# Conditioned linear layer and causal attention, each with a residual

A Trainium2 kernel in raw Bass, and a series of changes to it. Each change is traced through the code, then its result is given.

The kernel handles 64 sequences in 8 groups of 8, with a prologue, a first section, a `Fori` of steady sections and a last section on every engine, and an epilogue on all but GpSimd. The tensor engine fills the two banks of `work` in the fixed order of a fill list, and the counters `full[b]` and `emptied[b]` pass each bank to the scalar or vector engine and back. Scores go through `score`, `prob`, `pT`, `probT` and `av` chunk by chunk, four chunks of four heads per group. The vector engine masks, takes row maxima and row sums, GpSimd shifts and normalises, and the scalar engine applies the exponential and copies PSUM out. Semaphores such as `scored`, `masked`, `pT_copied`, `av_full` and `attn_done` carry one running count over all groups, and the sync engine loads the next group while it stores the previous one.

## The reference

~~~python
import numpy as np
import jax
import jax.numpy as jnp
def _softmax(x, axis=-1):
    return jax.nn.softmax(x, axis=axis)
def _gelu(x):
    return jax.nn.gelu(x, approximate=True)
def _silu(x):
    return jax.nn.silu(x)
def _sigmoid(x):
    return jax.nn.sigmoid(x)
def _layernorm(x, axis=-1, eps=1e-05):
    m = jnp.mean(x, axis=axis, keepdims=True)
    v = jnp.var(x, axis=axis, keepdims=True)
    return (x - m) / jnp.sqrt(v + eps)
def _scatter_add(tgt, idx, src, axis=0):
    return tgt.at[idx].add(src)
def _segment_sum(src, seg, n):
    return jax.ops.segment_sum(src, seg, n)
kernel_name = 'mk_cond_resid_d2_seqx_r4_7fd898'
def setup_inputs(seed: int=0):
    np.random.seed(seed)
    _w = jnp.asarray
    def _rec_inputs():
        import jax
        import jax.numpy as jnp
        _rk = jax.random.key(seed)
        x = -7.109e-05 + 0.9999 * jax.random.normal(jax.random.fold_in(_rk, 1), (64, 64, 512), jnp.float32)
        _lenS = 64 - jax.random.randint(jax.random.fold_in(_rk, 7), (64,), 0, max(1, 64 // 4) + 1, jnp.int32)
        _lenS2 = 64 - jax.random.randint(jax.random.fold_in(_rk, 8), (64,), 0, max(1, 64 // 4) + 1, jnp.int32)
        itok_B_1_198 = jax.random.randint(jax.random.fold_in(_rk, 11), (64,), 1, 199, jnp.int32)
        cond_1 = jax.random.uniform(jax.random.fold_in(_rk, 12), (64, 1), jnp.float32, 0.0, 1.37214)
        return (x, itok_B_1_198, cond_1)
    x, itok_B_1_198, cond_1 = _rec_inputs()
    def _L0_cond_setup():
        import jax, jax.numpy as jnp
        import numpy as np
        B, C, T = (128, 64, 512)
        S, D = (200, 64)
        key = jax.random.key(seed)
        k1, k2, k3 = jax.random.split(key, 3)
        x = jax.random.normal(k1, (B, C, T), dtype=jnp.float32)
        conditions = jax.random.randint(k2, (B,), 0, S, dtype=jnp.int64)
        weights = jax.random.normal(k3, (S, C, D), dtype=jnp.float32) / jnp.sqrt(jnp.float32(C))
        return {'x': x, 'conditions': conditions, 'weights': weights}
    _L0_cond_all = _L0_cond_setup()
    _L0_cond_in = {k: v for k, v in _L0_cond_all.items() if k in ('weights',)}
    del _L0_cond_all
    def _L1_cond_setup():
        import jax, jax.numpy as jnp
        import numpy as np
        B, S, D_MODEL, NHEAD = (4, 512, 512, 16)
        HEAD_DIM = D_MODEL // NHEAD
        key = jax.random.key(seed)
        ks = jax.random.split(key, 6)
        scale = 1.0 / np.sqrt(D_MODEL)
        return {'hidden_states': jax.random.normal(ks[0], (B, S, D_MODEL), dtype=jnp.float32), 'attention_precision': jax.random.uniform(ks[1], (B, 1, 1), dtype=jnp.float32, minval=0.5, maxval=2.0), 'Wq': jax.random.normal(ks[2], (D_MODEL, D_MODEL), dtype=jnp.float32) * scale, 'Wk': jax.random.normal(ks[3], (D_MODEL, D_MODEL), dtype=jnp.float32) * scale, 'Wv': jax.random.normal(ks[4], (D_MODEL, D_MODEL), dtype=jnp.float32) * scale, 'Wo': jax.random.normal(ks[5], (D_MODEL, D_MODEL), dtype=jnp.float32) * scale}
    _L1_cond_all = _L1_cond_setup()
    _L1_cond_in = {k: v for k, v in _L1_cond_all.items() if k in ('Wq', 'Wk', 'Wv', 'Wo')}
    del _L1_cond_all
    return {'x': x, 'itok_B_1_198': itok_B_1_198, 'cond_1': cond_1, 'L0_cond_weights': _L0_cond_in['weights'], 'L1_cond_Wq': _L1_cond_in['Wq'], 'L1_cond_Wk': _L1_cond_in['Wk'], 'L1_cond_Wv': _L1_cond_in['Wv'], 'L1_cond_Wo': _L1_cond_in['Wo']}
def reference(x, itok_B_1_198, cond_1, L0_cond_weights, L1_cond_Wq, L1_cond_Wk, L1_cond_Wv, L1_cond_Wo):
    import jax
    import jax.numpy as jnp
    def _L0_cond_ref(x, conditions, weights):
        import jax, jax.numpy as jnp
        import numpy as np
        B, C, T = (128, 64, 512)
        S, D = (200, 64)
        w = weights[conditions]
        return jnp.einsum('bct,bcd->bdt', x, w)
    def _L1_cond_ref(hidden_states, attention_precision, Wq, Wk, Wv, Wo):
        import jax, jax.numpy as jnp
        import numpy as np
        B, S, D_MODEL, NHEAD = (4, 512, 512, 16)
        HEAD_DIM = D_MODEL // NHEAD
        b, s, _ = hidden_states.shape
        def proj(x, W):
            y = jnp.einsum('bsd,ed->bse', x, W)
            return y.reshape(b, s, NHEAD, HEAD_DIM).transpose(0, 2, 1, 3)
        q = proj(hidden_states, Wq)
        k = proj(hidden_states, Wk)
        v = proj(hidden_states, Wv)
        beta = jnp.minimum(attention_precision, 4.0)[:, None]
        q = q * beta
        scores = jnp.einsum('bhqd,bhkd->bhqk', q, k) / np.sqrt(HEAD_DIM)
        causal = jnp.tril(jnp.ones((s, s), dtype=bool))
        scores = jnp.where(causal, scores, jnp.finfo(scores.dtype).min)
        attn = jax.nn.softmax(scores, axis=-1)
        out = jnp.einsum('bhqk,bhkd->bhqd', attn, v)
        out = out.transpose(0, 2, 1, 3).reshape(b, s, D_MODEL)
        return jnp.einsum('bsd,ed->bse', out, Wo)
    x = x + _L0_cond_ref(x, itok_B_1_198, L0_cond_weights)
    x = x + _L1_cond_ref(x, cond_1[:, None, :], L1_cond_Wq, L1_cond_Wk, L1_cond_Wv, L1_cond_Wo)
    return x
_drawn_inputs = setup_inputs
def setup_inputs(seed=0):
    import zlib
    import numpy as np
    out = dict(_drawn_inputs(seed))
    spreads = {}
    factors = {}
    for name, (base, spread) in spreads.items():
        noise = np.random.default_rng([zlib.crc32(name.encode()), seed]).standard_normal(out[name].shape)
        drawn = base * np.exp(spread * noise) if base else spread * noise
        out[name] = jnp.asarray(drawn.astype(out[name].dtype))
    for name, factor in factors.items():
        out[name] = (out[name] * factor).astype(out[name].dtype)
    return out
~~~

## The kernel

This version passes the check below.

~~~python
from contextlib import ExitStack
import concourse.bass as bass
from concourse import mybir
P = 128
F32 = mybir.dt.float32
F32R = mybir.dt.float32r
I32 = mybir.dt.int32
ALU = mybir.AluOpType
ACT = mybir.ActivationFunctionType
AX_X = mybir.AxisListType.X
MASKED = -3.0e38
BETA_MAX = 4.0
def cond_attention_kernel(nc, x, cond_index, precision, cond_w, wq, wk, wv, wo, out):
    B, S, D = x.shape
    NCOND = cond_w.shape[0]
    HD = 32
    HALF = P // 2
    C = D // P
    R = P // HD
    PAIRS = 4
    GB = 2 * PAIRS
    TOK = GB * S
    G = B // GB
    SLOTS = R * GB // 2
    INV_SQRT = float(HD) ** -0.5
    assert S == HALF and TOK == 512 and D == 512 and G >= 3
    PROLOGUE = ([f"wq{j}" for j in range(C)] + [f"wk{j}" for j in range(C)] + [f"l{p}" for p in range(PAIRS)]
                + [f"t{p}" for p in range(PAIRS)] + [f"wv{j}" for j in range(C)] + [f"wo{j}" for j in range(C)])
    TAIL = ["o0", "o1", "l0", "o2", "l1", "t0", "o3", "P0", "l2", "t1", "A0", "l3", "t2", "P1", "t3", "A1"]
    STEADY = ["q0", "k0", "q1", "k1", "q2", "k2", "q3", "k3", "v0", "v1", "v2", "v3"] + [s for s in TAIL if s[0] in "olt"]
    FIRST = [f for f in STEADY if f[0] != "o"]
    LAST = [f for f in STEADY if f[0] not in "lt"]
    EPILOGUE = [f"o{p}" for p in range(PAIRS)]
    class Section:
        def __init__(self, fills, base, g, first=False, last=False):
            self.at = {f: n for n, f in enumerate(fills)}
            self.base, self.g, self.first, self.last = base, g, first, last
        def bank(self, f):
            return self.at[f] % 2
        def before(self, f):
            return self.base + self.at[f] // 2
    n_pro, n_first, n_steady = len(PROLOGUE) // 2, len(FIRST) // 2, len(STEADY) // 2
    n_last = len(LAST) // 2
    prologue = Section(PROLOGUE, 0, None)
    section_first = Section(FIRST, n_pro, 0, first=True)
    def steady(g):
        return Section(STEADY, g * n_steady + (n_pro + n_first - n_steady), g)
    section_last = Section(LAST, (G - 1) * n_steady + (n_pro + n_first - n_steady), G - 1, last=True)
    epilogue = Section(EPILOGUE, section_last.base + n_last, G)
    x_v = x.rearrange("(g p b) s d -> g (b s) p d", p=PAIRS, b=2)
    out_v = out.rearrange("(g p b) s d -> g p (b s) d", p=PAIRS, b=2)
    idx_v = cond_index.rearrange("(o b) -> o b", o=1)
    w_chunks = {k: w.rearrange("(c p) d -> p c d", p=P) for k, w in (("wq", wq), ("wk", wk), ("wv", wv), ("wo", wo))}
    WEIGHTS = ("wq", "wk", "wv", "wo")
    with ExitStack() as ctx:
        def sb(name, shape, dt=F32):
            return ctx.enter_context(nc.sbuf_tensor(name, shape, dt))
        def psum(name, shape):
            return ctx.enter_context(nc.psum_tensor(name, shape, F32))
        def sem(name):
            return ctx.enter_context(nc.semaphore(name))
        x_sb = sb("x_sb", [P, PAIRS, D])
        x1 = sb("x1", [P, PAIRS, D])
        xres = sb("xres", [P, PAIRS, D])
        y = sb("y", [P, PAIRS, D])
        x1T_h = sb("x1T_h", [P, C, TOK], F32R)
        x1T_l = sb("x1T_l", [P, C, TOK], F32R)
        wT_h = {k: sb(k + "T_h", [P, C, D], F32R) for k in WEIGHTS}
        wT_l = {k: sb(k + "T_l", [P, C, D], F32R) for k in WEIGHTS}
        QT = sb("QT", [P, C, TOK])
        KT = sb("KT", [P, C, TOK])
        V = sb("V", [P, PAIRS, D])
        prob = sb("prob", [P, C, SLOTS, S])
        probT = sb("probT", [P, R // 2, 2, PAIRS // 2, 2, S])
        attnT_h = sb("attnT_h", [P, C, TOK], F32R)
        attnT_l = sb("attnT_l", [P, C, TOK], F32R)
        wblk = sb("wblk", [P, PAIRS, P])
        ident = sb("ident", [P, P])
        tri = sb("tri", [P, P])
        mask = sb("mask", [P, S])
        idx = sb("idx", [1, B], I32)
        beta = sb("beta", [P, B])
        rowmax = sb("rowmax", [P, C, SLOTS])
        rowsum = sb("rowsum", [P, C, SLOTS])
        rowinv = sb("rowinv", [P, C, SLOTS])
        raw = {"wq": prob[:, 0:2].rearrange("p a s k -> p (a s k)").rearrange("p (c d) -> p c d", c=C),
               "wk": prob[:, 2:4].rearrange("p a s k -> p (a s k)").rearrange("p (c d) -> p c d", c=C),
               "wv": y[:, :, :], "wo": xres[:, :, :]}
        work = psum("work", [P, 2, 512])
        score = psum("score", [P, 2, 512])
        pT = psum("pT", [P, 2, 512])
        av = psum("av", [P, 2, 512])
        full = [sem(f"full{b}") for b in range(2)]
        emptied = [sem(f"emptied{b}") for b in range(2)]
        high_done = sem("high_done")
        raw_loaded = {k: sem(k + "_loaded") for k in WEIGHTS}
        idx_loaded = sem("idx_loaded")
        beta_loaded = sem("beta_loaded")
        x_loaded = sem("x_loaded")
        w_loaded = sem("w_loaded")
        beta_ready = sem("beta_ready")
        ident_zero = sem("ident_zero")
        ident_ready = sem("ident_ready")
        tri_zero = sem("tri_zero")
        tri_ready = sem("tri_ready")
        wblk_zero = sem("wblk_zero")
        mask_ready = sem("mask_ready")
        kept = sem("kept")
        scored = sem("scored")
        masked = sem("masked")
        maxed = sem("maxed")
        shifted = sem("shifted")
        exped = sem("exped")
        summed = sem("summed")
        inverted = sem("inverted")
        normed = sem("normed")
        pT_full = sem("pT_full")
        pT_copied = sem("pT_copied")
        attending = sem("attending")
        av_full = sem("av_full")
        attn_high = sem("attn_high")
        attn_done = sem("attn_done")
        stored = sem("stored")
        block = ctx.enter_context(nc.Block())
        def wait(eng, s, value):
            if isinstance(value, int) and value <= 0:
                return
            eng.wait_ge(s, value)
        def wait_full(eng, sec, f):
            wait(eng, full[sec.bank(f)], sec.before(f) + 1)
        def wait_emptied(eng, sec, f):
            wait(eng, emptied[sec.bank(f)], sec.before(f) + 1)
        @block.sync
        def _(sp):
            def load_group(g, n):
                sp.dma_start(x_sb[:, :, :], x_v[bass.ds(g, 1)].rearrange("o q p d -> (o q) p d")
                             ).then_inc(x_loaded, 16)
                for b in range(GB):
                    p, b2 = b // 2, b % 2
                    s = sp.value_load(idx[0:1, bass.ds(g * GB + b, 1)], min_val=0, max_val=NCOND - 1)
                    sp.dma_start(wblk[b2 * HALF:(b2 + 1) * HALF, p, b2 * HALF:(b2 + 1) * HALF],
                                 cond_w[bass.ds(s, 1)].rearrange("o c d -> (o c) d")).then_inc(w_loaded, 16)
            def store_group(sec, g):
                for p in range(PAIRS):
                    wait_emptied(sp, sec, f"o{p}")
                    sp.dma_start(out_v[bass.ds(g, 1), p].rearrange("o q d -> (o q) d"), y[:, p, :]
                                 ).then_inc(stored, 16)
            sp.dma_start(idx[:, :], idx_v).then_inc(idx_loaded, 16)
            sp.wait_ge(idx_loaded, 16)
            sp.wait_ge(wblk_zero, 1)
            load_group(0, 0)
            def section(sec, previous_l3):
                g = sec.g
                if not sec.last:
                    wait_emptied(sp, previous_l3, "l3")
                    load_group(g + 1, g + 1)
                if not sec.first:
                    store_group(sec, g - 1)
            section(section_first, prologue)
            wait_emptied(sp, section_first, "l3")
            load_group(2, 2)
            store_group(steady(1), 0)
            with sp.Fori(2, G - 1) as g:
                section(steady(g), steady(g - 1))
            section(section_last, None)
            store_group(epilogue, G - 1)
            sp.wait_ge(stored, 16 * PAIRS * G)
        @block.gpsimd
        def _(pool):
            nc.gpsimd.memset(wblk[:, :, :], 0.0).then_inc(wblk_zero, 1)
            nc.gpsimd.memset(ident[:, :], 0.0).then_inc(ident_zero, 1)
            pool.wait_ge(ident_zero, 1)
            nc.gpsimd.affine_select(out=ident[:, :], in_=ident[:, :], compare_op=ALU.not_equal, fill=1.0, base=0,
                                    pattern=[[-1, P]], channel_multiplier=1).then_inc(ident_ready, 1)
            nc.gpsimd.memset(tri[:, :], 0.0).then_inc(tri_zero, 1)
            pool.wait_ge(tri_zero, 1)
            nc.gpsimd.affine_select(out=tri[:, :], in_=tri[:, :], compare_op=ALU.is_ge, fill=MASKED, base=0,
                                    pattern=[[-1, P]], channel_multiplier=1).then_inc(tri_ready, 1)
            def broadcast(t, c):
                return t[:, c, :].unsqueeze(2).to_broadcast([P, SLOTS, S])
            def shift(g, c):
                wait(pool, maxed, g * C + c + 1)
                nc.gpsimd.tensor_tensor(prob[:, c], prob[:, c], broadcast(rowmax, c), ALU.subtract
                                        ).then_inc(shifted, 1)
            def normalise(g, c):
                wait(pool, inverted, g * C + c + 1)
                nc.gpsimd.tensor_tensor(prob[:, c], prob[:, c], broadcast(rowinv, c), ALU.mult
                                        ).then_inc(normed, 1)
            def section(sec):
                for c in range(C):
                    shift(sec.g, c)
                    normalise(sec.g, c)
            section(section_first)
            with pool.Fori(1, G - 1) as g:
                section(steady(g))
            section(section_last)
        @block.scalar
        def _(act):
            act.dma_start(raw["wq"], w_chunks["wq"]).then_inc(raw_loaded["wq"], 16)
            act.dma_start(raw["wk"], w_chunks["wk"]).then_inc(raw_loaded["wk"], 16)
            act.dma_start(beta[:, :], precision.rearrange("b o -> o b").to_broadcast([P, B])).then_inc(beta_loaded, 16)
            act.dma_start(raw["wv"], w_chunks["wv"]).then_inc(raw_loaded["wv"], 16)
            act.dma_start(raw["wo"], w_chunks["wo"]).then_inc(raw_loaded["wo"], 16)
            def copy(o, i):
                return nc.scalar.activation(o, i, ACT.Copy)
            def weight_high(k, j):
                f = f"{k}{j}"
                wait_full(act, prologue, f)
                copy(wT_h[k][:, j, :], work[:, prologue.bank(f), :]).then_inc(high_done, 1)
            def x1T_high(sec, p):
                f = f"t{p}"
                wait_full(act, sec, f)
                copy(x1T_h[:, :, p * P:(p + 1) * P],
                     work[:, sec.bank(f), :].rearrange("q (c t) -> q c t", c=C)).then_inc(high_done, 1)
            def empty_to(sec, f, dst):
                wait_full(act, sec, f)
                copy(dst, work[:, sec.bank(f), :]).then_inc(emptied[sec.bank(f)], 1)
            def k_copy(sec, c):
                empty_to(sec, f"k{c}", KT[:, c, :])
            def v_copy(sec, p):
                empty_to(sec, f"v{p}", V[:, p, :])
            def exp(g, c):
                wait(act, shifted, g * C + c + 1)
                nc.scalar.activation(prob[:, c], prob[:, c], ACT.Exp, scale=INV_SQRT).then_inc(exped, 1)
            def pT_copy(g, c):
                wait(act, pT_full, g * C + c + 1)
                copy(probT[:].rearrange("q a b c d e -> q (a b c d e)"), pT[:].rearrange("q a b -> q (a b)")
                     ).then_inc(pT_copied, 1)
            def attn_hi(g, c):
                wait(act, av_full, g * C + c + 1)
                copy(attnT_h[:, c, :].rearrange("q (p b s) -> q b p s", p=PAIRS, b=2),
                     av[:, :, 0:TOK // 2].rearrange("q b (p s) -> q b p s", p=PAIRS)).then_inc(attn_high, 1)
            def keep(sec, p):
                if not sec.first:
                    wait_emptied(act, sec, f"o{p}")
                elif p == 0:
                    for f in ("l3", "l2", f"wo{C - 1}", f"wo{C - 2}"):
                        wait_emptied(act, prologue, f)
                copy(xres[:, p, :], x1[:, p, :]).then_inc(kept, 1)
            def section(sec):
                g = sec.g
                if not sec.first:
                    pT_copy(g - 1, 2)
                k_copy(sec, 0)
                if not sec.first:
                    attn_hi(g - 1, 2)
                    pT_copy(g - 1, 3)
                k_copy(sec, 1)
                exp(g, 0)
                if not sec.first:
                    attn_hi(g - 1, 3)
                k_copy(sec, 2)
                exp(g, 1)
                k_copy(sec, 3)
                v_copy(sec, 0)
                exp(g, 2)
                v_copy(sec, 1)
                v_copy(sec, 2)
                exp(g, 3)
                v_copy(sec, 3)
                for kind, n in TAIL:
                    n = int(n)
                    if kind == "o":
                        keep(sec, n)
                    if kind == "t" and not sec.last:
                        x1T_high(sec, n)
                    if kind == "P":
                        pT_copy(g, n)
                    if kind == "A":
                        attn_hi(g, n)
            for j in range(C):
                weight_high("wq", j)
            for j in range(C):
                weight_high("wk", j)
            for p in range(PAIRS):
                x1T_high(prologue, p)
            for j in range(C):
                weight_high("wv", j)
            for j in range(C):
                weight_high("wo", j)
            section(section_first)
            with act.Fori(1, G - 1) as g:
                section(steady(g))
            section(section_last)
            for c in (2, 3):
                pT_copy(G - 1, c)
                attn_hi(G - 1, c)
        @block.vector
        def _(dve):
            high_per_group = PAIRS
            high_weights = 4 * C
            def weight_low(k, j):
                f = f"{k}{j}"
                n = {"wq": 0, "wk": C, "wv": 2 * C + PAIRS, "wo": 3 * C + PAIRS}[k] + j
                wait(dve, high_done, n + 1)
                nc.vector.tensor_tensor(wT_l[k][:, j, :], work[:, prologue.bank(f), :],
                                        wT_h[k][:, j, :].bitcast(F32), ALU.subtract
                                        ).then_inc(emptied[prologue.bank(f)], 1)
            def x1_add(sec, p):
                f = f"l{p}"
                if sec is prologue:
                    wait(dve, x_loaded, 16)
                else:
                    wait(dve, kept, sec.g * PAIRS + p + 1)
                wait_full(dve, sec, f)
                nc.vector.tensor_tensor(x1[:, p, :], work[:, sec.bank(f), :], x_sb[:, p, :], ALU.add
                                        ).then_inc(emptied[sec.bank(f)], 1)
            def x1T_low(sec, p, g_next):
                f = f"t{p}"
                n = 2 * C + p if sec is prologue else g_next * high_per_group + high_weights + p
                wait(dve, high_done, n + 1)
                nc.vector.tensor_tensor(x1T_l[:, :, p * P:(p + 1) * P],
                                        work[:, sec.bank(f), :].rearrange("q (c t) -> q c t", c=C),
                                        x1T_h[:, :, p * P:(p + 1) * P].bitcast(F32), ALU.subtract
                                        ).then_inc(emptied[sec.bank(f)], 1)
            def q_scale(sec, c):
                f = f"q{c}"
                wait_full(dve, sec, f)
                nc.vector.tensor_tensor(QT[:, c, :].rearrange("q (b s) -> q b s", b=GB),
                                        work[:, sec.bank(f), :].rearrange("q (b s) -> q b s", b=GB),
                                        beta[:, bass.ds(sec.g * GB, GB)].unsqueeze(2).to_broadcast([P, GB, S]),
                                        ALU.mult).then_inc(emptied[sec.bank(f)], 1)
            def mask_scores(g, c):
                wait(dve, scored, (g * C + c) * 2 + 2)
                nc.vector.tensor_tensor(prob[:, c], score[:].rearrange("q a (n k) -> q (a n) k", k=S),
                                        mask[:, :].unsqueeze(1).to_broadcast([P, SLOTS, S]), ALU.add
                                        ).then_inc(masked, 1)
            def max_rows(g, c):
                wait(dve, masked, g * C + c + 1)
                nc.vector.reduce_max(rowmax[:, c, :], prob[:, c], AX_X).then_inc(maxed, 1)
            def sum_rows(g, c):
                wait(dve, exped, g * C + c + 1)
                nc.vector.reduce_sum(rowsum[:, c, :], prob[:, c], AX_X).then_inc(summed, 1)
                wait(dve, summed, g * C + c + 1)
                nc.vector.reciprocal(rowinv[:, c, :], rowsum[:, c, :]).then_inc(inverted, 1)
            def attn_lo(g, c):
                wait(dve, attn_high, g * C + c + 1)
                nc.vector.tensor_tensor(attnT_l[:, c, :].rearrange("q (p b s) -> q b p s", p=PAIRS, b=2),
                                        av[:, :, 0:TOK // 2].rearrange("q b (p s) -> q b p s", p=PAIRS),
                                        attnT_h[:, c, :].bitcast(F32).rearrange("q (p b s) -> q b p s",
                                                                                p=PAIRS, b=2),
                                        ALU.subtract).then_inc(attn_done, 1)
            def residual(sec, p):
                f = f"o{p}"
                if p == 0:
                    wait(dve, stored, (sec.g - 1) * 16 * PAIRS)
                wait_full(dve, sec, f)
                nc.vector.tensor_tensor(y[:, p, :], work[:, sec.bank(f), :], xres[:, p, :], ALU.add
                                        ).then_inc(emptied[sec.bank(f)], 1)
            def section(sec):
                g = sec.g
                q_scale(sec, 0)
                if not sec.first:
                    attn_lo(g - 1, 2)
                q_scale(sec, 1)
                mask_scores(g, 0)
                max_rows(g, 0)
                if not sec.first:
                    attn_lo(g - 1, 3)
                sum_rows(g, 0)
                q_scale(sec, 2)
                mask_scores(g, 1)
                max_rows(g, 1)
                q_scale(sec, 3)
                sum_rows(g, 1)
                mask_scores(g, 2)
                max_rows(g, 2)
                sum_rows(g, 2)
                mask_scores(g, 3)
                max_rows(g, 3)
                sum_rows(g, 3)
                for kind, n in TAIL:
                    n = int(n)
                    if kind == "o" and not sec.first:
                        residual(sec, n)
                    if kind == "l" and not sec.last:
                        x1_add(sec, n)
                    if kind == "t" and not sec.last:
                        x1T_low(sec, n, g + 1)
                    if kind == "A":
                        attn_lo(g, n)
            dve.wait_ge(tri_ready, 1)
            nc.vector.tensor_copy(mask[0:HALF, :], tri[0:HALF, 0:HALF]).then_inc(mask_ready, 1)
            nc.vector.tensor_copy(mask[HALF:P, :], tri[HALF:P, HALF:P]).then_inc(mask_ready, 1)
            dve.wait_ge(beta_loaded, 16)
            nc.vector.tensor_scalar(beta[:, :], beta[:, :], BETA_MAX, None, ALU.min).then_inc(beta_ready, 1)
            for j in range(C):
                weight_low("wq", j)
            for j in range(C):
                weight_low("wk", j)
            for p in range(PAIRS):
                x1_add(prologue, p)
            for p in range(PAIRS):
                x1T_low(prologue, p, 0)
            for j in range(C):
                weight_low("wv", j)
            for j in range(C):
                weight_low("wo", j)
            dve.wait_ge(mask_ready, 2)
            dve.wait_ge(beta_ready, 1)
            section(section_first)
            with dve.Fori(1, G - 1) as g:
                section(steady(g))
            section(section_last)
            for c in (2, 3):
                attn_lo(G - 1, c)
            for p in range(PAIRS):
                residual(epilogue, p)
        @block.tensor
        def _(pe):
            def start_fill(sec, f):
                wait(pe, emptied[sec.bank(f)], sec.before(f))
                return work[:, sec.bank(f), :]
            def transpose_weight(k, j):
                f = f"{k}{j}"
                if j == 0:
                    pe.wait_ge(raw_loaded[k], 16)
                bank = start_fill(prologue, f)
                for c in range(C):
                    last = nc.tensor.transpose(bank[:, c * P:(c + 1) * P], raw[k][:, c, j * P:(j + 1) * P], ident[:, :])
                last.then_inc(full[prologue.bank(f)], 1)
            def first_layer(sec, p, g_next):
                f = f"l{p}"
                if p == 0:
                    wait(pe, x_loaded, (g_next + 1) * 16)
                    wait(pe, w_loaded, (g_next + 1) * (16 * GB))
                bank = start_fill(sec, f)
                nc.tensor.matmul(bank, wblk[:, p, :], x_sb[:, p, :], start=True, stop=True
                                 ).then_inc(full[sec.bank(f)], 1)
            def transpose_x1(sec, p):
                f = f"t{p}"
                bank = start_fill(sec, f)
                wait_emptied(pe, sec, f"l{p}")
                for c in range(C):
                    last = nc.tensor.transpose(bank[:, c * P:(c + 1) * P], x1[:, p, c * P:(c + 1) * P], ident[:, :])
                last.then_inc(full[sec.bank(f)], 1)
            def product(sec, f, left, right):
                bank = start_fill(sec, f)
                n = 0
                for c in range(C):
                    for a, b in ((1, 0), (0, 1), (0, 0)):
                        last = nc.tensor.matmul(bank, left[a](c), right[b](c), start=(n == 0), stop=(n == 3 * C - 1))
                        n += 1
                last.then_inc(full[sec.bank(f)], 1)
            def project_T(sec, kind, c):
                if kind == "q" and c == 0:
                    for b in range(2):
                        wait(pe, emptied[b], sec.base)
                k = "w" + kind
                product(sec, f"{kind}{c}", [lambda j: wT_h[k][:, j, c * P:(c + 1) * P],
                                            lambda j: wT_l[k][:, j, c * P:(c + 1) * P]],
                        [lambda j: x1T_h[:, j, :], lambda j: x1T_l[:, j, :]])
            def project_v(sec, p):
                product(sec, f"v{p}", [lambda j: x1T_h[:, j, p * P:(p + 1) * P],
                                       lambda j: x1T_l[:, j, p * P:(p + 1) * P]],
                        [lambda j: wT_h["wv"][:, j, :], lambda j: wT_l["wv"][:, j, :]])
            def project_out(sec, p):
                if p == 0:
                    wait(pe, attn_done, sec.g * C)
                product(sec, f"o{p}", [lambda j: attnT_h[:, j, p * P:(p + 1) * P],
                                       lambda j: attnT_l[:, j, p * P:(p + 1) * P]],
                        [lambda j: wT_h["wo"][:, j, :], lambda j: wT_l["wo"][:, j, :]])
            def scores(sec, c, i):
                if i == 0:
                    for kind in "qk":
                        wait_emptied(pe, sec, f"{kind}{c}")
                    wait(pe, masked, sec.g * C + c)
                else:
                    wait(pe, scored, (sec.g * C + c) * 2 + 1)
                for p in range(PAIRS):
                    for b2 in range(2):
                        for j in range(2):
                            r, b, x2 = 2 * j + i, 2 * p + b2, p % 2
                            slot = (i * 2 + p // 2) * 2 + b2
                            last = nc.tensor.matmul(
                                score[x2 * HALF:(x2 + 1) * HALF, j, slot * S:(slot + 1) * S],
                                QT[r * HD:(r + 1) * HD, c, b * S:(b + 1) * S],
                                KT[r * HD:(r + 1) * HD, c, b * S:(b + 1) * S], start=True, stop=True)
                last.then_inc(scored, 1)
            def transpose_prob(g, c):
                wait(pe, normed, g * C + c + 1)
                wait(pe, pT_copied, g * C + c)
                for n in range(SLOTS // 2):
                    last = nc.tensor.transpose(pT[:, n // 4, (n % 4) * P:(n % 4 + 1) * P],
                                               prob[:, c, 2 * n:2 * n + 2, :].rearrange("q a k -> q (a k)"),
                                               ident[:, :])
                last.then_inc(pT_full, 1)
            def attend(g, c):
                wait(pe, attn_done, g * C + c)
                pe.wait_ge(pT_copied, g * C + c + 1).then_inc(attending, 1)
                for p in range(PAIRS):
                    for r in range(R):
                        for b2 in range(2):
                            h = c * R + r
                            last = nc.tensor.matmul(
                                av[r * HD:(r + 1) * HD, b2, p * S:(p + 1) * S],
                                V[b2 * HALF:(b2 + 1) * HALF, p, h * HD:(h + 1) * HD],
                                probT[b2 * HALF:(b2 + 1) * HALF, r // 2, r % 2, p // 2, p % 2, :],
                                start=True, stop=True)
                last.then_inc(av_full, 1)
            def section(sec):
                g = sec.g
                project_T(sec, "q", 0)
                if not sec.first:
                    transpose_prob(g - 1, 2)
                project_T(sec, "k", 0)
                if not sec.first:
                    attend(g - 1, 2)
                scores(sec, 0, 0)
                project_T(sec, "q", 1)
                scores(sec, 0, 1)
                if not sec.first:
                    transpose_prob(g - 1, 3)
                project_T(sec, "k", 1)
                if not sec.first:
                    attend(g - 1, 3)
                scores(sec, 1, 0)
                project_T(sec, "q", 2)
                scores(sec, 1, 1)
                project_T(sec, "k", 2)
                project_T(sec, "q", 3)
                scores(sec, 2, 0)
                project_T(sec, "k", 3)
                scores(sec, 2, 1)
                project_v(sec, 0)
                scores(sec, 3, 0)
                project_v(sec, 1)
                scores(sec, 3, 1)
                project_v(sec, 2)
                project_v(sec, 3)
                for kind, n in TAIL:
                    n = int(n)
                    if kind == "o" and not sec.first:
                        project_out(sec, n)
                    if kind == "l" and not sec.last:
                        first_layer(sec, n, g + 1)
                    if kind == "t" and not sec.last:
                        transpose_x1(sec, n)
                    if kind == "P":
                        transpose_prob(g, n)
                    if kind == "A":
                        if n == 0:
                            wait_emptied(pe, sec, "v2")
                            wait_emptied(pe, sec, "v3")
                        attend(g, n)
            pe.wait_ge(ident_ready, 1)
            for k in ("wq", "wk"):
                for j in range(C):
                    transpose_weight(k, j)
            for p in range(PAIRS):
                first_layer(prologue, p, 0)
            for p in range(PAIRS):
                transpose_x1(prologue, p)
            for k in ("wv", "wo"):
                for j in range(C):
                    transpose_weight(k, j)
            section(section_first)
            with pe.Fori(1, G - 1) as g:
                section(steady(g))
            section(section_last)
            for c in (2, 3):
                transpose_prob(G - 1, c)
                attend(G - 1, c)
            for p in range(PAIRS):
                project_out(epilogue, p)
_INS = ["x", "itok_B_1_198", "cond_1", "L0_cond_weights", "L1_cond_Wq", "L1_cond_Wk", "L1_cond_Wv", "L1_cond_Wo"]
def kernel(**inputs):
    import numpy as _np
    import concourse.bacc as _bacc
    from concourse import mybir as _mybir
    from concourse.bass_utils import run_bass_kernel_spmd as _run
    nc = _bacc.Bacc("TRN2", target_bir_lowering=False, num_devices=1)
    arrays, args = {}, []
    for name in _INS:
        a = _np.ascontiguousarray(inputs[name])
        arrays[f"in_{name}_dram"] = a
        args.append(nc.dram_tensor(f"in_{name}_dram", a.shape, _mybir.dt.from_np(a.dtype), kind="ExternalInput").ap())
    shape = _np.shape(inputs["x"])
    args.append(nc.dram_tensor("out_0_dram", shape, _mybir.dt.float32, kind="ExternalOutput").ap())
    cond_attention_kernel(nc, *args)
    r = _run(nc, [arrays], core_ids=[0])
    return r.results[0]["out_0_dram"]
~~~

## The check

Each version is built for the chip and then run in the instruction-level simulator with its race detector on. The run must end, and the outputs must be finite and agree with the reference within bounds. A version can fail by a data race (a PSUM bank conflict among them), a semaphore race, a deadlock, NaN or inf, wrong values, a read of memory that it has not written, or a refusal by the build. The simulator fills memory that was never written with NaN and refuses most reads of bytes that still belong to an earlier tile.

## Change 1, to the kernel above

~~~diff
--- before.py
+++ after.py
@@ -93,7 +93,7 @@
         full = [sem(f"full{b}") for b in range(2)]
         emptied = [sem(f"emptied{b}") for b in range(2)]
         high_done = sem("high_done")
-        raw_loaded = {k: sem(k + "_loaded") for k in WEIGHTS}
+        raw_loaded = {k: sem(k + "_loaded") for k in ("wq", "wk", "wo")}
         idx_loaded = sem("idx_loaded")
         beta_loaded = sem("beta_loaded")
         x_loaded = sem("x_loaded")
@@ -116,11 +116,12 @@
         normed = sem("normed")
         pT_full = sem("pT_full")
         pT_copied = sem("pT_copied")
+        y_moved = sem("y_moved")
+        raw_loaded["wv"] = y_moved
         attending = sem("attending")
         av_full = sem("av_full")
         attn_high = sem("attn_high")
         attn_done = sem("attn_done")
-        stored = sem("stored")
         block = ctx.enter_context(nc.Block())
         def wait(eng, s, value):
             if isinstance(value, int) and value <= 0:
@@ -144,7 +145,7 @@
                 for p in range(PAIRS):
                     wait_emptied(sp, sec, f"o{p}")
                     sp.dma_start(out_v[bass.ds(g, 1), p].rearrange("o q d -> (o q) d"), y[:, p, :]
-                                 ).then_inc(stored, 16)
+                                 ).then_inc(y_moved, 16)
             sp.dma_start(idx[:, :], idx_v).then_inc(idx_loaded, 16)
             sp.wait_ge(idx_loaded, 16)
             sp.wait_ge(wblk_zero, 1)
@@ -164,7 +165,7 @@
                 section(steady(g), steady(g - 1))
             section(section_last, None)
             store_group(epilogue, G - 1)
-            sp.wait_ge(stored, 16 * PAIRS * G)
+            sp.wait_ge(y_moved, 16 + 16 * PAIRS * G)
         @block.gpsimd
         def _(pool):
             nc.gpsimd.memset(wblk[:, :, :], 0.0).then_inc(wblk_zero, 1)
@@ -343,7 +344,7 @@
             def residual(sec, p):
                 f = f"o{p}"
                 if p == 0:
-                    wait(dve, stored, (sec.g - 1) * 16 * PAIRS)
+                    wait(dve, y_moved, (sec.g - 1) * 16 * PAIRS + 16)
                 wait_full(dve, sec, f)
                 nc.vector.tensor_tensor(y[:, p, :], work[:, sec.bank(f), :], xres[:, p, :], ALU.add
                                         ).then_inc(emptied[sec.bank(f)], 1)
~~~

The change replaces `raw_loaded["wv"]` and `stored` with one semaphore, `y_moved`, and raises by 16 the thresholds in `residual` and in the final wait of the sync engine. Two things are to be checked: whether `transpose_weight` can see `y_moved` reach 16 only through the load of `wv`, and whether the `residual` threshold is reached only after every earlier store has finished reading `y`.

`raw_loaded["wv"] = y_moved` stands before the engine blocks, so the scalar engine's load into `raw["wv"]` adds 16 to `y_moved`, and `transpose_weight("wv", 0)` waits for 16. The other increments come from `store_group`, where each store follows `wait_emptied(sp, sec, f"o{p}")`. That count comes from `residual`, which needs `project_out` of section 1 or later, and the tensor engine issues that behind the `wv` transposes. At the transposes the load alone can supply the 16.

Before `residual` of section `g`, the issued stores are those of groups 0 to `g - 2`, because the stores of group `g - 1` wait for this section's residuals. They add `(g - 1) * 64`, and the load adds 16. The threshold `(g - 1) * 16 * PAIRS + 16` is that whole sum. The Trainium skill's DMA page lets transfers that share a semaphore finish in any order, but the full sum needs every one. The final wait asks for 16 + 16 * 4 * 8 = 528: the load and 32 stores.

Verdict: it passes the check.

Result: the version passed the check.

## Change 2, to the kernel above

~~~diff
--- before.py
+++ after.py
@@ -476,7 +476,8 @@
                                 score[x2 * HALF:(x2 + 1) * HALF, j, slot * S:(slot + 1) * S],
                                 QT[r * HD:(r + 1) * HD, c, b * S:(b + 1) * S],
                                 KT[r * HD:(r + 1) * HD, c, b * S:(b + 1) * S], start=True, stop=True)
-                last.then_inc(scored, 1)
+                if i == 1:
+                    last.then_inc(scored, 1)
             def transpose_prob(g, c):
                 wait(pe, normed, g * C + c + 1)
                 wait(pe, pT_copied, g * C + c)
~~~

The change makes `scores` increment `scored` only in its call with `i == 1`, so each chunk adds one instead of two. Two things are to be checked: whether the wait on `scored` at `(sec.g * C + c) * 2 + 1` in `scores` can be met by earlier increments, and whether the threshold in `mask_scores` equals the count reached once both halves of that chunk are written.

In `section` the tensor engine runs `scores(sec, 0, 0)`, then `project_T(sec, "q", 1)`, then `scores(sec, 0, 1)`. Under `if i == 1:` the first call adds nothing to `scored`. The second call takes the `else` branch, `wait(pe, scored, (sec.g * C + c) * 2 + 1)`, which asks for 1 when `sec.g` and `c` are 0. `scored` is 0, and its next increment hangs on the last matmul of that same call, behind the wait. The tensor engine waits for its own later instruction.

`mask_scores(0, 0)` asks for `(g * C + c) * 2 + 2`, which is 2, while the finished chunk would bring the count to 1. This is a second fault, but the tensor engine stops before even that 1 arrives. The vector engine therefore stays in this wait, so `masked` and `maxed` remain 0. GpSimd's `shift(0, 0)` waits for `maxed` at 1, and the scalar engine waits in `k_copy(sec, 1)` for the product `k1`, which the tensor engine issues behind the stuck call. All of them hang on the tensor engine, which cannot go on.

Verdict: it deadlocks.

Result: the version deadlocked.

~~~text
DeadlockException: Deadlock detected!
simulate(): machine quiescent with 71 timeline(s) still parked — deadlock:
  core 0 I-1036: parked on SemWait { wait: SyncWait { sync_type: semaphore, id: 121, ant_name: Some("scored"), wait_mode: sem_ge_imm, wait_value: Some(2), wait_reg: None }, receive_overhead_ns: 7 }
  core 0 I-1038: parked on DeviceAcquire { device: Engine { engine: DVE, component: WAIT_STAGE }, role: OTHER, parts: DeviceParts { mask: 65535, mode: 0 } }
  core 0 I-1040: parked on DeviceAcquire { device: Engine { engine: DVE, component: WAIT_STAGE }, role: OTHER, parts: DeviceParts { mask: 65535, mode: 0 } }
  core 0 I-1042: parked on DeviceAcquire { device: Engine { engine: DVE, component: WAIT_STAGE }, role: OTHER, parts: DeviceParts { mask: 65535, mode: 0 } }
[cut]
~~~

## Change 3, to the kernel above

~~~diff
--- before.py
+++ after.py
@@ -321,7 +321,7 @@
                                         beta[:, bass.ds(sec.g * GB, GB)].unsqueeze(2).to_broadcast([P, GB, S]),
                                         ALU.mult).then_inc(emptied[sec.bank(f)], 1)
             def mask_scores(g, c):
-                wait(dve, scored, (g * C + c) * 2 + 2)
+                wait(dve, scored, g * C + c + 1)
                 nc.vector.tensor_tensor(prob[:, c], score[:].rearrange("q a (n k) -> q (a n) k", k=S),
                                         mask[:, :].unsqueeze(1).to_broadcast([P, SLOTS, S]), ALU.add
                                         ).then_inc(masked, 1)
~~~

The change lowers the threshold at which `mask_scores` waits on `scored` from `(g * C + c) * 2 + 2` to `g * C + c + 1`. Two things are to be checked: whether that count is reached only after both calls of `scores` for the chunk have written `score`, and whether the `masked` increment still tells the tensor engine that `score` may be overwritten.

`scores` runs twice per chunk, and each call ends with `last.then_inc(scored, 1)`. For the first chunk the count is 1 after `scores(sec, 0, 0)` and 2 after `scores(sec, 0, 1)`, and the new threshold is 1. The first call writes slots 0 to 3, columns 0 to 255 of both banks of `score`; the second writes slots 4 to 7, columns 256 to 511 of the same banks. `mask_scores` reads all of `score[:]`. The vector engine's preceding wait, in `q_scale(sec, 1)`, is for the product `q1`, issued ahead of the second call. Nothing orders the read against the second half, and the Trainium skill's PSUM page counts a TensorE write and a VectorE read in one bank and quadrant as a collision.

The `masked` increment still follows the end of the read, so the next chunk's `i == 0` matmuls cannot write under that read. The `i == 1` matmuls do not wait on `masked`, so it does not separate them from the read. For the second chunk the threshold 2 is met by the first chunk alone.

Verdict: it fails with a data race.

Result: the version failed with a data race.

~~~text
PsumBankConflict: PSUM bank conflict (core 0): DVE READ(score) and the earlier PE WRITE(score) both use PSUM bank 2, partitions 0-31, and nothing orders them: the earlier instruction is PE instruction #147 and engine DVE is only synchronized with PE instructions through #136. Two engines may not access one 2048-byte PSUM bank within the same 32-partition quadrant at the same time, reads included and whether or not their bytes overlap (here partitions 0-63 on PE and 0-127 on DVE): the bank is one single-ported RAM per partition and the hardware does not arbitrate. On trn2 the NEFF runs to completion and NRT reports TRAINIUM_NC_ERROR_TYPE_PSUM_COLLISION (NRT_EXEC_COMPLETED_WITH_ERR, code 1004), a colliding read can return corrupted data and a colliding Activation or DVE write is mostly dropped; measured for every pairing of a PE write, an Activation read or write and a DVE read or write in one block, clean across quadrants and across banks. Order the two with a semaphore wait, or put them on different banks. (neuron-cc's scheduler fences such pairs, in a pass concourse does not run; Tile serializes the accesses to each PSUM bank.)
[cut]
~~~

## Change 4, to the kernel above

~~~diff
--- before.py
+++ after.py
@@ -465,8 +465,6 @@
                     for kind in "qk":
                         wait_emptied(pe, sec, f"{kind}{c}")
                     wait(pe, masked, sec.g * C + c)
-                else:
-                    wait(pe, scored, (sec.g * C + c) * 2 + 1)
                 for p in range(PAIRS):
                     for b2 in range(2):
                         for j in range(2):
~~~

The change removes the wait on `scored` that the tensor engine makes before the `i == 1` matmuls of `scores`. Two things are to be checked: whether the `i == 1` matmuls, from other row groups into the same banks of `score`, stay apart from those of `i == 0`, and whether the `scored` threshold in `mask_scores` still covers both halves of the chunk.

In `scores`, `r` is `2 * j + i`: for `j = 0` it is 0 in the first call and 1 in the second. `QT` and `KT` are read from partition `r * HD`, so one bank of `score` is written from row tile 0 by `i == 0` and from row tile 32 by `i == 1`, on the same output partitions. Between the two calls for `c = 0` stands `project_T(sec, "q", 1)`. Its `start_fill` waits for `q_scale(sec, 0)`, which was released by the product `q0`, issued before the `i == 0` matmuls. No wait covers those matmuls. The Trainium skill's PSUM page leaves it to software to synchronise row tiles that write one bank, so the two halves are unordered writers.

Each call still ends with `last.then_inc(scored, 1)`, and `mask_scores` asks for `(g * C + c) * 2 + 2`, so its read still follows both halves. The twelve matmuls of `q1` stand between the halves in program order, but that is no semaphore wait on the first half.

Verdict: it fails with a data race.

Result: the version failed with a data race.

~~~text
PsumBankConflict: PSUM bank conflict (core 0): PE WRITE(score) and the earlier PE WRITE(score) both use PSUM bank 2, partitions 0-31, and nothing orders them: the earlier instruction is PE instruction #119 and engine PE is only synchronized with PE instructions through #108. PSUM collision: two Tensor Engine matmuls from different row tiles (stationary operands at SBUF partitions 0 and 32, tiling mode 32x64) write the same PSUM bank quadrant (partitions 0-63 and 0-63) without ordering. The PE array runs different row tiles of one tiling mode concurrently; on trn2 this is NRT error 1004 (PSUM_COLLISION) at 4 or more fp32 columns per matmul and silently wrong sums at 1-2 columns. Order the two with a semaphore wait, or put them on different banks. (neuron-cc's scheduler fences such pairs, in a pass concourse does not run; Tile serializes the accesses to each PSUM bank.)
[cut]
~~~

## Change 5, to the kernel above

~~~diff
--- before.py
+++ after.py
@@ -26,8 +26,8 @@
     assert S == HALF and TOK == 512 and D == 512 and G >= 3
     PROLOGUE = ([f"wq{j}" for j in range(C)] + [f"wk{j}" for j in range(C)] + [f"l{p}" for p in range(PAIRS)]
                 + [f"t{p}" for p in range(PAIRS)] + [f"wv{j}" for j in range(C)] + [f"wo{j}" for j in range(C)])
-    TAIL = ["o0", "o1", "l0", "o2", "l1", "t0", "o3", "P0", "l2", "t1", "A0", "l3", "t2", "P1", "t3", "A1"]
-    STEADY = ["q0", "k0", "q1", "k1", "q2", "k2", "q3", "k3", "v0", "v1", "v2", "v3"] + [s for s in TAIL if s[0] in "olt"]
+    TAIL_ORDER = ["o0", "o1", "l0", "o2", "l1", "t0", "o3", "l2", "t1", "l3", "t2", "t3"]
+    STEADY = ["q0", "k0", "q1", "k1", "q2", "k2", "q3", "k3", "v0", "v1", "v2", "v3"] + TAIL_ORDER
     FIRST = [f for f in STEADY if f[0] != "o"]
     LAST = [f for f in STEADY if f[0] not in "lt"]
     EPILOGUE = [f"o{p}" for p in range(PAIRS)]
@@ -256,18 +256,18 @@
                 exp(g, 2)
                 v_copy(sec, 1)
                 v_copy(sec, 2)
+                pT_copy(g, 0)
                 exp(g, 3)
                 v_copy(sec, 3)
-                for kind, n in TAIL:
-                    n = int(n)
-                    if kind == "o":
-                        keep(sec, n)
-                    if kind == "t" and not sec.last:
-                        x1T_high(sec, n)
-                    if kind == "P":
-                        pT_copy(g, n)
-                    if kind == "A":
-                        attn_hi(g, n)
+                attn_hi(g, 0)
+                pT_copy(g, 1)
+                for f in TAIL_ORDER:
+                    p = int(f[1])
+                    if f[0] == "o":
+                        keep(sec, p)
+                    if f[0] == "t" and not sec.last:
+                        x1T_high(sec, p)
+                attn_hi(g, 1)
             for j in range(C):
                 weight_high("wq", j)
             for j in range(C):
@@ -369,16 +369,16 @@
                 mask_scores(g, 3)
                 max_rows(g, 3)
                 sum_rows(g, 3)
-                for kind, n in TAIL:
-                    n = int(n)
-                    if kind == "o" and not sec.first:
-                        residual(sec, n)
-                    if kind == "l" and not sec.last:
-                        x1_add(sec, n)
-                    if kind == "t" and not sec.last:
-                        x1T_low(sec, n, g + 1)
-                    if kind == "A":
-                        attn_lo(g, n)
+                attn_lo(g, 0)
+                for f in TAIL_ORDER:
+                    p = int(f[1])
+                    if f[0] == "o" and not sec.first:
+                        residual(sec, p)
+                    if f[0] == "l" and not sec.last:
+                        x1_add(sec, p)
+                    if f[0] == "t" and not sec.last:
+                        x1T_low(sec, p, g + 1)
+                attn_lo(g, 1)
             dve.wait_ge(tri_ready, 1)
             nc.vector.tensor_copy(mask[0:HALF, :], tri[0:HALF, 0:HALF]).then_inc(mask_ready, 1)
             nc.vector.tensor_copy(mask[HALF:P, :], tri[HALF:P, HALF:P]).then_inc(mask_ready, 1)
@@ -527,22 +527,22 @@
                 project_v(sec, 1)
                 scores(sec, 3, 1)
                 project_v(sec, 2)
+                transpose_prob(g, 0)
                 project_v(sec, 3)
-                for kind, n in TAIL:
-                    n = int(n)
-                    if kind == "o" and not sec.first:
-                        project_out(sec, n)
-                    if kind == "l" and not sec.last:
-                        first_layer(sec, n, g + 1)
-                    if kind == "t" and not sec.last:
-                        transpose_x1(sec, n)
-                    if kind == "P":
-                        transpose_prob(g, n)
-                    if kind == "A":
-                        if n == 0:
-                            wait_emptied(pe, sec, "v2")
-                            wait_emptied(pe, sec, "v3")
-                        attend(g, n)
+                wait_emptied(pe, sec, "v2")
+                wait_emptied(pe, sec, "v3")
+                attend(g, 0)
+                for n, f in enumerate(TAIL_ORDER):
+                    p = int(f[1])
+                    if f[0] == "o" and not sec.first:
+                        project_out(sec, p)
+                    if n == 0:
+                        transpose_prob(g, 1)
+                    if f[0] == "l" and not sec.last:
+                        first_layer(sec, p, g + 1)
+                    if f[0] == "t" and not sec.last:
+                        transpose_x1(sec, p)
+                attend(g, 1)
             pe.wait_ge(ident_ready, 1)
             for k in ("wq", "wk"):
                 for j in range(C):
~~~

The change replaces `TAIL` with `TAIL_ORDER` and moves the transposes of chunks 0 and 1 and the attention of chunk 0 to new places on the tensor, scalar and vector engines. Two things are to be checked: whether `project_out` finishes reading the previous group's `attnT_h` and `attnT_l` before `attn_hi(g, 0)` and `attn_lo(g, 0)` overwrite them, and whether the three new orders contain no cycle of waits.

The tensor engine now issues `attend(g, 0)` after `project_v(sec, 3)` and then walks `TAIL_ORDER`, which begins with `o0`. `attn_hi(g, 0)` waits for `av_full` at `g * C + 1`, the count given by the last matmul of `attend(g, 0)`, and writes `attnT_h[:, 0, :]`, all 512 tokens. The four `project_out` calls of section `g` multiply group `g - 1`, and each reads 128 tokens of that slice. They stand behind `attend(g, 0)`, so `av_full` does not cover them. Section 0 has no `o` fills; in section 1 the scalar engine writes group 1's chunk 0 unordered against the reads for group 0. `attn_lo(g, 0)` treats `attnT_l` likewise, but it waits for `attn_high`, so the write to `attnT_h` is met first.

`attend(g, 0)` needs the copies of `v2` and `v3` and `pT_copy(g, 0)`, all placed before `attn_hi(g, 0)` on the scalar engine. `pT_copy(g, 1)` needs `transpose_prob(g, 1)`, behind `project_out(sec, 0)`, whose `attn_done` count of `g * C` comes from `attn_lo(g - 1, 3)`. These waits close no circle.

Verdict: it fails with a data race.

Result: the version failed with a data race.

~~~text
RaceCondition: Single-core race (core 0)
WRITE(attnT_h) without proper synchronization with prior op READ(attnT_h) which is PE instruction #851, but this WRITE is only synchronized with PE instructions through #848.
Prior Instruction I-2362 :  PE Matmult out=[dt.float32@work_set:[[1024, 128], [1, 512]]] in=[dt.float32r@woT_h_set:[[2048, 128], [1, 512]], dt.float32r@attnT_h_set:[[2048, 128], [1, 128]]] start_tensor_calc=False stop_tensor_calc=False tile_size=(128, 128) tile_position=(0, 0) 
Current Instruction I-879 : ACT Activation wait:S[av_full]>=R[Activation_tmp_838] out=[dt.float32r@attnT_h_set:[[2048, 128], [64, 2], [128, 4], [1, 64]]] in=[dt.float32@av_set:[[1024, 128], [512, 2], [1, 256]], 0, 1, 0] func=ActivationFunctionType.Copy  update:S[attn_high]++1
~~~

## Change 6, to the kernel above

~~~diff
--- before.py
+++ after.py
@@ -26,8 +26,8 @@
     assert S == HALF and TOK == 512 and D == 512 and G >= 3
     PROLOGUE = ([f"wq{j}" for j in range(C)] + [f"wk{j}" for j in range(C)] + [f"l{p}" for p in range(PAIRS)]
                 + [f"t{p}" for p in range(PAIRS)] + [f"wv{j}" for j in range(C)] + [f"wo{j}" for j in range(C)])
-    TAIL = ["o0", "o1", "l0", "o2", "l1", "t0", "o3", "P0", "l2", "t1", "A0", "l3", "t2", "P1", "t3", "A1"]
-    STEADY = ["q0", "k0", "q1", "k1", "q2", "k2", "q3", "k3", "v0", "v1", "v2", "v3"] + [s for s in TAIL if s[0] in "olt"]
+    TAIL_ORDER = ["o0", "o1", "l0", "o2", "l1", "t0", "o3", "l2", "t1", "l3", "t2", "t3"]
+    STEADY = ["q0", "k0", "q1", "k1", "q2", "k2", "q3", "k3", "v0", "v1", "v2", "v3"] + TAIL_ORDER
     FIRST = [f for f in STEADY if f[0] != "o"]
     LAST = [f for f in STEADY if f[0] not in "lt"]
     EPILOGUE = [f"o{p}" for p in range(PAIRS)]
@@ -256,18 +256,18 @@
                 exp(g, 2)
                 v_copy(sec, 1)
                 v_copy(sec, 2)
+                pT_copy(g, 0)
                 exp(g, 3)
                 v_copy(sec, 3)
-                for kind, n in TAIL:
-                    n = int(n)
-                    if kind == "o":
-                        keep(sec, n)
-                    if kind == "t" and not sec.last:
-                        x1T_high(sec, n)
-                    if kind == "P":
-                        pT_copy(g, n)
-                    if kind == "A":
-                        attn_hi(g, n)
+                attn_hi(g, 0)
+                pT_copy(g, 1)
+                for f in TAIL_ORDER:
+                    p = int(f[1])
+                    if f[0] == "o":
+                        keep(sec, p)
+                    if f[0] == "t" and not sec.last:
+                        x1T_high(sec, p)
+                attn_hi(g, 1)
             for j in range(C):
                 weight_high("wq", j)
             for j in range(C):
@@ -321,7 +321,7 @@
                                         beta[:, bass.ds(sec.g * GB, GB)].unsqueeze(2).to_broadcast([P, GB, S]),
                                         ALU.mult).then_inc(emptied[sec.bank(f)], 1)
             def mask_scores(g, c):
-                wait(dve, scored, (g * C + c) * 2 + 2)
+                wait(dve, scored, g * C + c + 1)
                 nc.vector.tensor_tensor(prob[:, c], score[:].rearrange("q a (n k) -> q (a n) k", k=S),
                                         mask[:, :].unsqueeze(1).to_broadcast([P, SLOTS, S]), ALU.add
                                         ).then_inc(masked, 1)
@@ -369,16 +369,16 @@
                 mask_scores(g, 3)
                 max_rows(g, 3)
                 sum_rows(g, 3)
-                for kind, n in TAIL:
-                    n = int(n)
-                    if kind == "o" and not sec.first:
-                        residual(sec, n)
-                    if kind == "l" and not sec.last:
-                        x1_add(sec, n)
-                    if kind == "t" and not sec.last:
-                        x1T_low(sec, n, g + 1)
-                    if kind == "A":
-                        attn_lo(g, n)
+                attn_lo(g, 0)
+                for f in TAIL_ORDER:
+                    p = int(f[1])
+                    if f[0] == "o" and not sec.first:
+                        residual(sec, p)
+                    if f[0] == "l" and not sec.last:
+                        x1_add(sec, p)
+                    if f[0] == "t" and not sec.last:
+                        x1T_low(sec, p, g + 1)
+                attn_lo(g, 1)
             dve.wait_ge(tri_ready, 1)
             nc.vector.tensor_copy(mask[0:HALF, :], tri[0:HALF, 0:HALF]).then_inc(mask_ready, 1)
             nc.vector.tensor_copy(mask[HALF:P, :], tri[HALF:P, HALF:P]).then_inc(mask_ready, 1)
@@ -476,7 +476,8 @@
                                 score[x2 * HALF:(x2 + 1) * HALF, j, slot * S:(slot + 1) * S],
                                 QT[r * HD:(r + 1) * HD, c, b * S:(b + 1) * S],
                                 KT[r * HD:(r + 1) * HD, c, b * S:(b + 1) * S], start=True, stop=True)
-                last.then_inc(scored, 1)
+                if i == 1:
+                    last.then_inc(scored, 1)
             def transpose_prob(g, c):
                 wait(pe, normed, g * C + c + 1)
                 wait(pe, pT_copied, g * C + c)
@@ -527,22 +528,22 @@
                 project_v(sec, 1)
                 scores(sec, 3, 1)
                 project_v(sec, 2)
+                transpose_prob(g, 0)
                 project_v(sec, 3)
-                for kind, n in TAIL:
-                    n = int(n)
-                    if kind == "o" and not sec.first:
-                        project_out(sec, n)
-                    if kind == "l" and not sec.last:
-                        first_layer(sec, n, g + 1)
-                    if kind == "t" and not sec.last:
-                        transpose_x1(sec, n)
-                    if kind == "P":
-                        transpose_prob(g, n)
-                    if kind == "A":
-                        if n == 0:
-                            wait_emptied(pe, sec, "v2")
-                            wait_emptied(pe, sec, "v3")
-                        attend(g, n)
+                wait_emptied(pe, sec, "v2")
+                wait_emptied(pe, sec, "v3")
+                attend(g, 0)
+                for n, f in enumerate(TAIL_ORDER):
+                    p = int(f[1])
+                    if f[0] == "o" and not sec.first:
+                        project_out(sec, p)
+                    if n == 0:
+                        transpose_prob(g, 1)
+                    if f[0] == "l" and not sec.last:
+                        first_layer(sec, p, g + 1)
+                    if f[0] == "t" and not sec.last:
+                        transpose_x1(sec, p)
+                attend(g, 1)
             pe.wait_ge(ident_ready, 1)
             for k in ("wq", "wk"):
                 for j in range(C):
~~~

The change reorders the section tails around `TAIL_ORDER`, increments `scored` once per chunk, and lowers the `mask_scores` threshold to `g * C + c + 1`. Two things are to be checked: whether the `scored` wait for `i == 1` in `scores` can be met by earlier increments, and whether `project_out` reads the previous group's `attnT_h` and `attnT_l` before `attn_hi(g, 0)` and `attn_lo(g, 0)` overwrite them.

In the first section the tensor engine runs `scores(sec, 0, 0)`, then `project_T(sec, "q", 1)`, then `scores(sec, 0, 1)`. With `if i == 1:` the first call leaves `scored` at 0. The second enters the unchanged `else` branch, `wait(pe, scored, (sec.g * C + c) * 2 + 1)`, which asks for 1. The one increment for this chunk sits on the last matmul of that call, behind the wait, so the tensor engine waits for itself. `mask_scores(0, 0)` asks for `g * C + c + 1`, also 1, which fits one increment per chunk, but none arrives. `masked` and `maxed` stay 0, `shift(0, 0)` on GpSimd waits for `maxed`, and the scalar engine waits in `k_copy(sec, 1)` for the product `k1`, which stands behind the stuck call.

`attend(g, 0)` now stands ahead of the `project_out` calls, so `av_full` lets `attn_hi(g, 0)`, and after it `attn_lo(g, 0)`, overwrite chunk 0 of `attnT_h` and `attnT_l` while group `g - 1` is still to be read. This second fault needs a section with `o` fills, so group 1 or later. The engines stop in chunk 0 of group 0.

Verdict: it deadlocks.

Result: the version deadlocked.

~~~text
DeadlockException: Deadlock detected!
simulate(): machine quiescent with 72 timeline(s) still parked — deadlock:
  core 0 I-1036: parked on SemWait { wait: SyncWait { sync_type: semaphore, id: 121, ant_name: Some("scored"), wait_mode: sem_ge_imm, wait_value: Some(1), wait_reg: None }, receive_overhead_ns: 7 }
  core 0 I-1038: parked on DeviceAcquire { device: Engine { engine: DVE, component: WAIT_STAGE }, role: OTHER, parts: DeviceParts { mask: 65535, mode: 0 } }
  core 0 I-1040: parked on DeviceAcquire { device: Engine { engine: DVE, component: WAIT_STAGE }, role: OTHER, parts: DeviceParts { mask: 65535, mode: 0 } }
  core 0 I-1042: parked on DeviceAcquire { device: Engine { engine: DVE, component: WAIT_STAGE }, role: OTHER, parts: DeviceParts { mask: 65535, mode: 0 } }
[cut]
~~~
